# A change to a kernel

A Trainium2 kernel in raw Bass. Each change is traced through the code before it is run; then its result is given, and at the end why.

## The inputs

From the reference program:

~~~python
kernel_name = 'mk_macaron_d1_jaxref_r8_c54fbb'
_drawn_inputs = setup_inputs
def setup_inputs(seed: int=0):
    np.random.seed(seed)
    _w = jnp.asarray
    def _L0_attn_setup():
        import jax, jax.numpy as jnp
        import numpy as np
        key = jax.random.key(seed)
        ks = jax.random.split(key, 5)
        B, T, D = (4, 512, 128)
        x = jax.random.normal(ks[0], (B, T, D), dtype=jnp.float32)
        Wqkv = jax.random.normal(ks[1], (D, 3 * D), dtype=jnp.float32) * D ** (-0.5)
        bqkv = jax.random.normal(ks[2], (3 * D,), dtype=jnp.float32) * 0.02
        Wout = jax.random.normal(ks[3], (D, D), dtype=jnp.float32) * D ** (-0.5)
        bout = jax.random.normal(ks[4], (D,), dtype=jnp.float32) * 0.02
        return {'x': x, 'Wqkv': Wqkv, 'bqkv': bqkv, 'Wout': Wout, 'bout': bout}
    _L0_attn_in = _L0_attn_setup()
    def _L0_ffn_setup():
        import jax, jax.numpy as jnp
        import numpy as np
        N_EMBD = 128
        NUM_EXPERTS = 8
        TOP_K = 2
        D_FF = 4 * N_EMBD
        B, S = (4, 256)
        key = jax.random.key(seed)
        ks = jax.random.split(key, 7)
        scale = lambda fan_in: 1.0 / np.sqrt(fan_in)
        x = jax.random.normal(ks[0], (B, S, N_EMBD), dtype=jnp.float32)
        W_router = jax.random.normal(ks[1], (N_EMBD, NUM_EXPERTS), dtype=jnp.float32) * scale(N_EMBD)
        b_router = jnp.zeros((NUM_EXPERTS,), dtype=jnp.float32)
        W1 = jax.random.normal(ks[2], (NUM_EXPERTS, N_EMBD, D_FF), dtype=jnp.float32) * scale(N_EMBD)
        b1 = jnp.zeros((NUM_EXPERTS, D_FF), dtype=jnp.float32)
        W2 = jax.random.normal(ks[3], (NUM_EXPERTS, D_FF, N_EMBD), dtype=jnp.float32) * scale(D_FF)
        b2 = jnpp = jnp.zeros((NUM_EXPERTS, N_EMBD), dtype=jnp.float32)
        return {'x': x, 'W_router': W_router, 'b_router': b_router, 'W1': W1, 'b1': b1, 'W2': W2, 'b2': b2}
    _L0_ffn_in = _L0_ffn_setup()
    _d = {'L0_attn_x': _L0_attn_in['x'], 'L0_attn_Wqkv': _L0_attn_in['Wqkv'], 'L0_attn_bqkv': _L0_attn_in['bqkv'], 'L0_attn_Wout': _L0_attn_in['Wout'], 'L0_attn_bout': _L0_attn_in['bout'], 'L0_ffn_W_router': _L0_ffn_in['W_router'], 'L0_ffn_b_router': _L0_ffn_in['b_router'], 'L0_ffn_W1': _L0_ffn_in['W1'], 'L0_ffn_b1': _L0_ffn_in['b1'], 'L0_ffn_W2': _L0_ffn_in['W2'], 'L0_ffn_b2': _L0_ffn_in['b2']}
    _x0 = _d['L0_attn_x']
    _d['L0_attn_x'] = jax.random.normal(jax.random.fold_in(jax.random.key(seed), 1), (4, 512, 128), dtype=_x0.dtype)
    del _x0
    return _d
def setup_inputs(seed=0):
    import zlib
    import numpy as np
    out = dict(_drawn_inputs(seed))
    spreads = {'L0_ffn_b_router': (0.0, 0.1), 'L0_ffn_b1': (0.0, 0.1), 'L0_ffn_b2': (0.0, 0.1)}
    factors = {'L0_attn_bqkv': 2.812}
    for name, (base, spread) in spreads.items():
        noise = np.random.default_rng([zlib.crc32(name.encode()), seed]).standard_normal(out[name].shape)
        drawn = base * np.exp(spread * noise) if base else spread * noise
        out[name] = jnp.asarray(drawn.astype(out[name].dtype))
    for name, factor in factors.items():
        out[name] = (out[name] * factor).astype(out[name].dtype)
    return out
~~~

## The kernel

This version passes the check below.

~~~python
from contextlib import ExitStack
import concourse.bass as bass
from concourse import mybir
P = 128
F32 = mybir.dt.float32
F16 = mybir.dt.float16
I32 = mybir.dt.int32
ALU = mybir.AluOpType
ACT = mybir.ActivationFunctionType
AX_X = mybir.AxisListType.X
EPS = 1e-5
W1_SCALE = 16.0
W2_SCALE = 64.0
HALVED = 0.5 / (W1_SCALE * W2_SCALE)
FAR = -3.0e38
UNITS = [(0, (0,)), (0, (1, 2)), (0, (3,)), (1, (0,)), (1, (1,)), (1, (2,)), (1, (3,))]
def macaron(nc, x, w_qkv, b_qkv, w_out, b_out, w_router, b_router, w1, b1, w2, b2, out):
    BATCH, SEQ, D = x.shape
    E, _, FF = w1.shape
    CH = FF // P
    TB = SEQ // P
    NT = BATCH * TB
    LAYERS = 2
    GROUP = TB * D
    AHEAD = 2
    HALF = E // 2
    assert D == P
    U = len(UNITS)
    tiles = [E + (2 * SEQ * len(bs) - E) // P for _, bs in UNITS]
    first = [sum(tiles[:u]) for u in range(U + 1)]
    MAXT = max(tiles)
    KMAX = max(len(bs) for _, bs in UNITS) * TB
    unit_of = {(l, b): u for u, (l, bs) in enumerate(UNITS) for b in bs}
    units_in = [sum(l == k for l, _ in UNITS) for k in range(LAYERS)]
    ROUTE_LEN, PICK_LEN, ATT_LEN = 11, 7, 27
    route0 = {0: 0, 1: 12, 2: 18, 3: 27}
    pick = {0: 11, 1: 29, 2: 39}
    weight_at = {(g, c): 19 + 8 * g + c for g in range(2) for c in range(CH)}
    begin = {0: 34}
    for u in range(1, U):
        begin[u] = begin[u - 1] + 2 * tiles[u - 1]
    GAP = 18
    att = {}
    for l, bs in UNITS[:units_in[0]]:
        u = unit_of[(0, bs[0])]
        done = begin[u] + 2 * tiles[u] + 4
        for n, b in enumerate(bs):
            att[b] = max(done + GAP + 14 * n, att[b - 1] + 14 if b else 0)
    route1 = {b: att[b] + ATT_LEN for b in range(BATCH)}
    for u in range(units_in[0], U):
        pick[u] = route1[UNITS[u][1][-1]] + ROUTE_LEN
        ready = pick[u] + PICK_LEN
        if ready + 1 > begin[u]:
            late = ready + 1 - begin[u]
            for k in range(u, U):
                begin[k] += late + late % 2
    spread = max(pick[u] for u in range(U)) + 8
    final = {}
    for u in range(units_in[0], U):
        for n, b in enumerate(UNITS[u][1]):
            final[b] = max(begin[u] + 2 * tiles[u] + 4 + GAP + 8 * n, spread + 2, final[b - 1] + 5 if b else 0)
    share0 = pick[units_in[0] - 1] + PICK_LEN
    share1 = spread
    TICKS = max(final.values()) + 8
    up_at = {begin[u] + 2 * j: (u, j) for u in range(U) for j in range(tiles[u])}
    down_at = {begin[u] + 2 * j + 2 * AHEAD + 1: (u, j) for u in range(U) for j in range(tiles[u])}
    def due(n, starts, k):
        return [i for i, t in starts.items() if n - t == k]
    x_v = x.rearrange("b (p j) d -> b p j d", j=TB)
    out_v = out.rearrange("b (p j) d -> b p j d", j=TB)
    ROOMS = 2
    room_tiles = [max(tiles[u] for u in range(U) if u % ROOMS == r) for r in range(ROOMS)]
    x_rows = [nc.dram_tensor(f"x_rows{r}", (room_tiles[r] * P, 2 * D), F16, kind="Internal").ap() for r in range(ROOMS)]
    y_rows = [nc.dram_tensor(f"y_rows{u}", (tiles[u] * P, D), F32, kind="Internal").ap() for u in range(U)]
    with ExitStack() as ctx:
        def sb(name, shape, dt=F32):
            return ctx.enter_context(nc.sbuf_tensor(name, shape, dt))
        def sem(name):
            return ctx.enter_context(nc.semaphore(name))
        bank = [ctx.enter_context(nc.psum_tensor(f"bank{i}", [P, 512], F32)) for i in range(8)]
        up_ps = bank[0:3]
        down_ps = bank[3]
        ps_a, ps_b, ps_c, ps_d = bank[4:8]
        res = sb("res", [P, NT, D])
        ident = sb("ident", [P, P])
        before16 = sb("before16", [P, P], F16)
        ones16 = sb("ones16", [P, P], F16)
        ones = sb("ones", [P, 1])
        ones_e = sb("ones_e", [P, E, E])
        before_e = sb("before_e", [P, E, E])
        prio = sb("prio", [P, E])
        iota_tile = sb("iota_tile", [P, MAXT])
        steps = sb("steps", [P, KMAX])
        pick2 = sb("pick2", [P, P], F16)
        w1_raw = sb("w1_raw", [P, E, FF])
        w2_raw = sb("w2_raw", [P, E, CH, D])
        w1_s = [[sb(f"w1_s{h}{c}", [P, E * P], F16) for c in range(CH)] for h in range(2)]
        w2_s = [sb(f"w2_s{c}", [P, E * 2 * D], F16) for c in range(CH)]
        wr = sb("wr", [P, E])
        wr_top = sb("wr_top", [P, E])
        b_r = sb("b_r", [P, E])
        wqkv = sb("wqkv", [P, 3 * D])
        wqkv_top = sb("wqkv_top", [P, 3 * D])
        wout = sb("wout", [P, D])
        b_o = sb("b_o", [P, D])
        b2_raw = sb("b2_raw", [64, E * D])
        b2_s = sb("b2_s", [P, E * D], F16)
        nought = sb("nought", [P, 2 * D], F16)
        R4 = LAYERS * BATCH * TB
        stats = sb("stats", [P, R4, 6])
        mv = sb("mv", [P, R4, 2])
        sq = sb("sq", [P, R4])
        root = sb("root", [P, R4])
        rstd = sb("rstd", [P, R4])
        shift = sb("shift", [P, R4])
        xn = sb("xn", [P, 2, TB, D])
        x_s = sb("x_s", [P, NT, 2, D], F16)
        xnT = sb("xnT", [P, 2, GROUP])
        lg = sb("lg", [P, NT, E])
        t0 = sb("t0", [P, NT, E])
        t1 = sb("t1", [P, NT, E])
        t2 = sb("t2", [P, E, E])
        t3 = sb("t3", [P, MAXT, E - 1])
        t4 = sb("t4", [P, E, KMAX])
        t5 = sb("t5", [P, 2, NT, E])
        top = sb("top", [P, 2, NT])
        pr = sb("pr", [P, NT])
        oh = sb("oh", [P, 2, NT, E])
        mask16 = sb("mask16", [P, NT, E], F16)
        til = sb("til", [P, E])
        start_t = sb("start_t", [P, E])
        base = sb("base", [P, NT, E])
        slot_f = sb("slot_f", [P, 2, NT])
        eid_f = sb("eid_f", [P, MAXT])
        slot_i = sb("slot_i", [P, LAYERS, 2, NT], I32)
        eid = sb("eid", [P, U, MAXT], I32)
        dlt = sb("dlt", [P, LAYERS, NT])
        ex = sb("ex", [P, LAYERS, NT])
        den = sb("den", [P, NT])
        wgt = sb("wgt", [P, LAYERS, 2, NT])
        xT = [sb(f"xT{i}", [P, 2, MAXT * P], F16) for i in range(3)]
        h_s = sb("h_s", [P, 3, 2, FF], F16)
        y_sb = [sb(f"y_sb{i}", [P, MAXT, D]) for i in range(2)]
        pairs = sb("pairs", [P, E * FF])
        assert E * FF >= 8 * GROUP
        w1_top = pairs[:, :].rearrange("p (e f) -> p e f", e=E)
        part, kxv, v_sb, res_b = (pairs[:, 2 * k * GROUP:2 * (k + 1) * GROUP].rearrange("p (b t d) -> p b t d", b=2, t=TB)
                                  for k in range(4))
        k_sq = sb("k_sq", [P, 2 * TB, D])
        wout_b = sb("wout_b", [P, 2, D])
        kv_sum = sb("kv_sum", [P, BATCH])
        a_mv = sb("a_mv", [P, NT, 2])
        a_stats = sb("a_stats", [P, NT, 6])
        a_sq = sb("a_sq", [P, 3, NT])
        a_root = sb("a_root", [P, 3, NT])
        a_rstd = sb("a_rstd", [P, 3, NT])
        a_shift = sb("a_shift", [P, NT])
        assert E * FF >= 8 * GROUP and E * CH * D >= 2 * BATCH * GROUP
        w1_room = w1_raw[:, :, :].rearrange("p e f -> p (e f)")
        w2_room = w2_raw[:, :, :, :].rearrange("p e c d -> p (e c d)")
        a_xn = w1_room[:, 0:2 * GROUP].rearrange("p (b t d) -> p b t d", b=2, t=TB)
        a_xT = w1_room[:, 2 * GROUP:4 * GROUP].rearrange("p (b n) -> p b n", b=2)
        q32 = w1_room[:, 4 * GROUP:6 * GROUP].rearrange("p (b n) -> p b n", b=2)
        q_sq = w1_room[:, 6 * GROUP:8 * GROUP].rearrange("p (b n) -> p b n", b=2)
        back = w2_room[:, 0:2 * BATCH * GROUP].rearrange("p (b c t d) -> p b c t d", b=BATCH, c=2, t=TB)
        x_in = [sem(f"x_in{b}") for b in range(BATCH)]
        wr_in = sem("wr_in")
        br_in = sem("br_in")
        qkv_in = sem("qkv_in")
        bq_in = sem("bq_in")
        wo_in = sem("wo_in")
        b2_in = sem("b2_in")
        w1_in = [sem(f"w1_in{g}") for g in range(2)]
        w2_in = [sem(f"w2_in{g}") for g in range(2)]
        b1_in = [sem(f"b1_in{g}") for g in range(2)]
        consts = sem("consts")
        x_blank = [sem(f"x_blank{r}") for r in range(ROOMS)]
        wr_ok = sem("wr_ok")
        qkv_less = sem("qkv_less")
        w1_less = sem("w1_less")
        a_one = sem("a_one")
        w1_hi = sem("w1_hi")
        w1_lo = sem("w1_lo")
        w2_hi = sem("w2_hi")
        w2_lo = sem("w2_lo")
        b2_hi = sem("b2_hi")
        b2_ok = sem("b2_ok")
        r_var = sem("r_var")
        r_dev = sem("r_dev")
        r_s = sem("r_s")
        r_xn = sem("r_xn")
        r_hi = sem("r_hi")
        r_lo = sem("r_lo")
        r_T = sem("r_T")
        r_xT = sem("r_xT")
        r_lg = sem("r_lg")
        r_lgc = sem("r_lgc")
        r_mask = sem("r_mask")
        r_dlt = sem("r_dlt")
        r_pre = sem("r_pre")
        r_base = sem("r_base")
        r_slot = sem("r_slot")
        r_eid = sem("r_eid")
        r_ex = sem("r_ex")
        s_done = [sem(f"s_done{u}") for u in range(U)]
        CHUNK = 5
        x_ld = [[sem(f"x_ld{i}_{c}") for c in range((MAXT + CHUNK - 1) // CHUNK)] for i in range(3)]
        e_up = sem("e_up")
        e_hi = sem("e_hi")
        e_lo = sem("e_lo")
        e_down = sem("e_down")
        e_y = sem("e_y")
        y_st = [sem(f"y_st{u}") for u in range(U)]
        c_got = [sem(f"c_got{b}") for b in range(BATCH)]
        c_part = sem("c_part")
        c_done = sem("c_done")
        a_var = sem("a_var")
        a_dev = sem("a_dev")
        a_s = sem("a_s")
        a_rb = sem("a_rb")
        a_n = sem("a_n")
        a_T = sem("a_T")
        a_xTc = sem("a_xTc")
        a_kvm = sem("a_kvm")
        a_q = sem("a_q")
        a_v = sem("a_v")
        a_kxv = sem("a_kxv")
        a_kk = sem("a_kk")
        a_rk = sem("a_rk")
        a_qe = sem("a_qe")
        a_p = sem("a_p")
        a_sum = sem("a_sum")
        a_rq = sem("a_rq")
        a_w = sem("a_w")
        a_y = sem("a_y")
        a_res = sem("a_res")
        chain = sem("chain")
        out_st = sem("out_st")
        def order(l, b):
            return l * BATCH + b
        def cols(l, b):
            return slice(order(l, b) * TB, order(l, b) * TB + TB)
        def span(u):
            bs = UNITS[u][1]
            return slice(bs[0] * TB, (bs[-1] + 1) * TB)
        def chunks(u):
            return [(k, min(k + CHUNK, tiles[u])) for k in range(0, tiles[u], CHUNK)]
        def stores(u):
            return (tiles[u] + 1) // 2
        block = ctx.enter_context(nc.Block())
        @block.sync
        def _(sp):
            def row(ap):
                return ap.rearrange("(a n) -> a n", a=1)
            def load_x(b):
                sp.dma_start(res[:, b * TB:(b + 1) * TB, :], x_v[b]).then_inc(x_in[b], 16)
            def load_up(g):
                es = slice(g * HALF, (g + 1) * HALF)
                sp.dma_start(w1_raw[:, es, :], w1[es].rearrange("e d f -> d e f")).then_inc(w1_in[g], 16)
                sp.dma_start(w1_top[:, es, :], w1[es, 0:1, :].rearrange("e a f -> a e f").to_broadcast((P, HALF, FF))).then_inc(w1_in[g], 16)
            def load_down(g):
                for e in range(g * HALF, (g + 1) * HALF):
                    sp.dma_start(w2_raw[:, e, :, :], w2[e].rearrange("(c p) d -> p c d", p=P)).then_inc(w2_in[g], 16)
            def load_blank(r):
                if r == 0:
                    sp.wait_ge(consts, 1)
                sp.dma_start(x_rows[r].rearrange("(p j) d -> p j d", p=P),
                             nought[:, :].unsqueeze(1).to_broadcast((P, room_tiles[r], 2 * D))).then_inc(x_blank[r], 16)
            def load_b1(g):
                es = slice(g * HALF, (g + 1) * HALF)
                sp.wait_ge(w1_less, g + 1)
                sp.dma_start(w1_raw[0:1, es, :], b1[es].rearrange("(a e) f -> a e f", a=1)).then_inc(b1_in[g], 16)
            load_x(0)
            sp.dma_start(wr[:, :], w_router).then_inc(wr_in, 16)
            sp.dma_start(wr_top[:, :], w_router[0:1, :].to_broadcast((P, E))).then_inc(wr_in, 16)
            sp.dma_start(b_r[:, :], row(b_router).to_broadcast((P, E))).then_inc(br_in, 16)
            load_up(0)
            load_x(1)
            load_down(0)
            load_blank(0)
            load_x(2)
            load_b1(0)
            for half in (0, 32):
                sp.dma_start(b2_raw[half:half + 1, :], b2.rearrange("(a e) d -> a (e d)", a=1)).then_inc(b2_in, 16)
            load_up(1)
            load_x(3)
            load_down(1)
            load_blank(1)
            sp.dma_start(wqkv[:, :], w_qkv).then_inc(qkv_in, 16)
            sp.dma_start(wqkv_top[:, :], w_qkv[0:1, :].to_broadcast((P, 3 * D))).then_inc(qkv_in, 16)
            sp.dma_start(wout[:, :], w_out).then_inc(wo_in, 16)
            sp.dma_start(b_o[:, :], row(b_out).to_broadcast((P, D))).then_inc(wo_in, 16)
            load_b1(1)
            sp.wait_ge(qkv_less, 1)
            sp.dma_start(wqkv[0:1, :], row(b_qkv)).then_inc(bq_in, 16)
            def load_sorted(u):
                sp.wait_ge(s_done[u], 16 * 2 * TB * len(UNITS[u][1]))
                if u >= 3:
                    sp.wait_ge(e_up, first[u - 2])
                for c, (k, m) in enumerate(chunks(u)):
                    sp.dma_start_transpose(xT[u % 3][:, :, k * P:m * P], x_rows[u % ROOMS][k * P:m * P, :]).then_inc(x_ld[u % 3][c], 16)
            def store_rows(u, k, m):
                sp.wait_ge(e_y, first[u] + m)
                sp.dma_start(y_rows[u][k * P:m * P, :].rearrange("(j p) d -> p j d", p=P), y_sb[u % 2][:, k:m, :]).then_inc(y_st[u], 16)
            def store_out(b):
                sp.wait_ge(c_done, order(1, b) + 1)
                sp.dma_start(out_v[b], res[:, b * TB:(b + 1) * TB, :]).then_inc(out_st, 16)
            for n in range(TICKS):
                for u in due(n, begin, -2):
                    load_sorted(u)
                if n in down_at:
                    u, j = down_at[n]
                    if j % 2 or j == tiles[u] - 1:
                        store_rows(u, j - j % 2, j + 1)
                for b in due(n, final, 5):
                    store_out(b)
            sp.wait_ge(out_st, 16 * BATCH)
        @block.gpsimd
        def _(pool):
            g = nc.gpsimd
            g.memset(nought[:, :], 0.0).then_inc(consts, 1)
            g.memset(ident[:, :], 0.0).then_inc(consts, 1)
            g.memset(xn[:, :, :, 0:1], 1.0).then_inc(consts, 1)
            g.memset(ones16[:, :], 1.0).then_inc(consts, 1)
            g.memset(ones[:, :], 1.0).then_inc(consts, 1)
            g.memset(ones_e[:, :, :], 1.0).then_inc(consts, 1)
            pool.wait_ge(consts, 6)
            g.affine_select(out=ident[:, :], in_=ident[:, :], compare_op=ALU.not_equal, fill=1.0, base=0,
                            pattern=[[-1, P]], channel_multiplier=1).then_inc(consts, 1)
            g.affine_select(out=before16[:, :], in_=ones16[:, :], compare_op=ALU.is_gt, fill=0.0, base=0,
                            pattern=[[1, P]], channel_multiplier=-1).then_inc(consts, 1)
            g.affine_select(out=before_e[:, :, :], in_=ones_e[:, :, :], compare_op=ALU.is_gt, fill=0.0, base=0,
                            pattern=[[1, E], [-1, E]], channel_multiplier=0).then_inc(consts, 1)
            g.iota(iota_tile[:, :], [[1, MAXT]], base=0, channel_multiplier=0,
                   allow_small_or_imprecise_dtypes=True).then_inc(consts, 1)
            g.iota(prio[:, :], [[-1, E]], base=E, channel_multiplier=0,
                   allow_small_or_imprecise_dtypes=True).then_inc(consts, 1)
            g.iota(steps[:, :], [[P, KMAX]], base=0, channel_multiplier=0,
                   allow_small_or_imprecise_dtypes=True).then_inc(consts, 1)
            pool.wait_ge(consts, 12)
            g.memset(steps[:, 0:1], -1.0).then_inc(consts, 1)
            g.memset(b2_raw[:, :], 0.0).then_inc(consts, 1)
            g.memset(b2_s[:, :], 0.0).then_inc(consts, 1)
            g.memset(pick2[:, :], 0.0).then_inc(consts, 1)
            pool.wait_ge(consts, 16)
            g.memset(pick2[0:1, :], W1_SCALE * W2_SCALE / 16.0).then_inc(consts, 1)
            pool.wait_ge(consts, 17)
            g.memset(pick2[32:33, :], W1_SCALE * W2_SCALE / 16.0).then_inc(consts, 1)
            def weight_up_less(g_):
                pool.wait_ge(w1_in[g_], 32)
                for e in range(g_ * HALF, (g_ + 1) * HALF):
                    r = g.tensor_tensor(w1_raw[:, e, :], w1_raw[:, e, :], w1_top[:, e, :], ALU.subtract)
                r.then_inc(w1_less, 1)
            def carry_one():
                pool.wait_ge(w1_lo, 2 * CH)
                g.memset(a_xn[:, :, :, 0:1], 1.0).then_inc(a_one, 1)
            def scatter(u):
                l, bs = UNITS[u]
                pool.wait_ge(r_lo, order(l, bs[-1]) + 1)
                pool.wait_ge(r_slot, u + 1)
                if u < ROOMS:
                    pool.wait_ge(x_blank[u], 16)
                else:
                    for c in range(len(chunks(u - ROOMS))):
                        pool.wait_ge(x_ld[(u - ROOMS) % 3][c], 16 * ((u - ROOMS) // 3 + 1))
                for t in range(bs[0] * TB, (bs[-1] + 1) * TB):
                    for c in range(2):
                        g.indirect_dma_start(x_rows[u % ROOMS], bass.IndirectOffsetOnAxis(ap=slot_i[:, l, c, t:t + 1], axis=0),
                                             x_s[:, t, :, :].rearrange("p h d -> p (h d)"), None,
                                             bounds_check=tiles[u] * P - 1, oob_is_err=False).then_inc(s_done[u], 16)
            def gather(u):
                l, bs = UNITS[u]
                pool.wait_ge(y_st[u], 16 * stores(u))
                for b in bs:
                    if l:
                        pool.wait_ge(c_done, order(0, b) + 1)
                    else:
                        pool.wait_ge(w2_lo, 2 * CH)
                    for t in range(TB):
                        for c in range(2):
                            g.indirect_dma_start(back[:, b, c, t, :], None, y_rows[u],
                                                 bass.IndirectOffsetOnAxis(ap=slot_i[:, l, c, b * TB + t:b * TB + t + 1], axis=0)
                                                 ).then_inc(c_got[b], 16)
            pool.wait_ge(consts, 18)
            weight_up_less(0)
            for n in range(TICKS):
                for u in due(n, pick, PICK_LEN):
                    scatter(u)
                    if u == 0:
                        weight_up_less(1)
                    if u == 1:
                        carry_one()
                for u in range(U):
                    if n == begin[u] + 2 * tiles[u] + 5:
                        gather(u)
        @block.scalar
        def _(act):
            s = nc.scalar
            def weight_hi(g, c):
                if c == 0:
                    act.wait_ge(b1_in[g], 16)
                es = slice(g * HALF, (g + 1) * HALF)
                s.activation(w1_s[0][c][:, :].rearrange("p (e f) -> p e f", e=E)[:, es, :], w1_raw[:, es, c * P:(c + 1) * P],
                             ACT.Copy, scale=W1_SCALE).then_inc(w1_hi, 1)
                if c == 0:
                    act.wait_ge(w2_in[g], 16 * HALF)
                s.activation(w2_s[c][:, :].rearrange("p (e h d) -> p e h d", e=E, h=2)[:, es, 0, :], w2_raw[:, es, c, :],
                             ACT.Copy, scale=W2_SCALE).then_inc(w2_hi, 1)
            def split_b2():
                act.wait_ge(b2_in, 32)
                act.wait_ge(consts, 18)
                s.activation(b2_s[0:33, :], b2_raw[0:33, :], ACT.Copy, scale=16.0).then_inc(b2_hi, 1)
            def route_root(l, b):
                act.wait_ge(r_var, order(l, b) + 1)
                s.activation(root[:, cols(l, b)], sq[:, cols(l, b)], ACT.Sqrt).then_inc(r_dev, 1)
            def route_norm(l, b, t):
                i = order(l, b)
                if t == 0:
                    act.wait_ge(r_s, i + 1)
                    if i >= 2:
                        act.wait_ge(r_T, i - 1)
                        act.wait_ge(r_lo, i - 1)
                for k in (t, t + 1):
                    r = s.activation(xn[:, i % 2, k, 1:D], res[:, b * TB + k, 1:D], ACT.Identity,
                                     scale=rstd[:, i * TB + k:i * TB + k + 1], bias=shift[:, i * TB + k:i * TB + k + 1])
                if t:
                    r.then_inc(r_xn, 1)
            def route_hi(l, b):
                i = order(l, b)
                act.wait_ge(r_xn, i + 1)
                if l:
                    act.wait_ge(s_done[unit_of[(0, b)]], 16 * 2 * TB * len(UNITS[unit_of[(0, b)]][1]))
                s.activation(x_s[:, b * TB:(b + 1) * TB, 0, :], xn[:, i % 2, :, :], ACT.Copy).then_inc(r_hi, 1)
            def route_xT(l, b):
                i = order(l, b)
                act.wait_ge(r_T, i + 1)
                if i >= 2:
                    act.wait_ge(r_lg, i - 1)
                s.activation(xnT[:, i % 2, :], ps_d[:, :], ACT.Copy).then_inc(r_xT, 1)
            def shares(l):
                act.wait_ge(r_dlt, sum(units_in[:l + 1]))
                s.activation(ex[:, l, :], dlt[:, l, :], ACT.Exp).then_inc(r_ex, 1)
            def hidden(u, j):
                q = first[u] + j
                act.wait_ge(e_up, q + 1)
                if q >= 3:
                    act.wait_ge(e_down, q - 2)
                s.activation(h_s[:, q % 3, 0, :], up_ps[q % 3][:, :], ACT.Relu).then_inc(e_hi, 1)
            def att_root(b):
                act.wait_ge(a_var, b + 1)
                s.activation(a_root[:, 0, b * TB:(b + 1) * TB], a_sq[:, 0, b * TB:(b + 1) * TB], ACT.Sqrt).then_inc(a_dev, 1)
            def att_norm(b, t):
                if t == 0:
                    act.wait_ge(a_s, b + 1)
                    if b >= 2:
                        act.wait_ge(a_T, b - 1)
                    elif b == 0:
                        act.wait_ge(a_one, 1)
                for k in (t, t + 1):
                    i = b * TB + k
                    r = s.activation(a_xn[:, b % 2, k, 1:D], res[:, i, 1:D], ACT.Identity,
                                     scale=a_rstd[:, 0, i:i + 1], bias=a_shift[:, i:i + 1])
                if t:
                    r.then_inc(a_n, 1)
            def att_xT(b):
                act.wait_ge(a_T, b + 1)
                if b >= 2:
                    act.wait_ge(a_q, b - 1)
                s.activation(a_xT[:, b % 2, :], ps_a[:, :], ACT.Copy).then_inc(a_xTc, 1)
            def att_v(b, h):
                act.wait_ge(a_kvm, 2 * b + h + 1)
                if b >= 2:
                    act.wait_ge(a_kxv, 2 * (b - 2) + h + 1)
                s.activation(v_sb[:, b % 2, 2 * h:2 * h + 2, :],
                             (ps_b, ps_c)[h][:, :].rearrange("p (t n) -> p t n", t=2)[:, :, D:2 * D], ACT.Copy).then_inc(a_v, 1)
            def att_kk(b, h):
                if b >= 2:
                    act.wait_ge(a_kk, 2 * b - 2)
                for t in (2 * h, 2 * h + 1):
                    act.wait_ge(a_kxv, 2 * b + h + 1)
                    r = s.activation(k_sq[:, (b % 2) * TB + t, :], (ps_b, ps_c)[h][:, (t % 2) * 2 * D:(t % 2) * 2 * D + D], ACT.Square,
                                     accum_out=a_sq[:, 1, b * TB + t:b * TB + t + 1])
                r.then_inc(a_kk, 1)
            def att_rk(b):
                act.wait_ge(a_kk, 2 * b + 2)
                s.activation(a_root[:, 1, b * TB:(b + 1) * TB], a_sq[:, 1, b * TB:(b + 1) * TB], ACT.Sqrt).then_inc(a_rk, 1)
            def att_q(b):
                act.wait_ge(a_q, b + 1)
                if b >= 2:
                    act.wait_ge(a_y, b - 1)
                s.activation(q32[:, b % 2, :], ps_a[:, :], ACT.Copy).then_inc(a_qe, 1)
            def att_qq(b):
                s.activation(q_sq[:, b % 2, :], ps_a[:, :], ACT.Square).then_inc(a_qe, 1)
            def att_rq(b):
                act.wait_ge(a_sum, b + 1)
                s.activation(a_root[:, 2, b * TB:(b + 1) * TB], ps_b[:, 0:TB], ACT.Sqrt).then_inc(a_rq, 1)
            for n in range(TICKS):
                for l, starts in ((0, route0), (1, route1)):
                    for b in due(n, starts, 3):
                        route_root(l, b)
                    for b in due(n, starts, 5):
                        route_norm(l, b, 0)
                    for b in due(n, starts, 6):
                        route_norm(l, b, 2)
                    for b in due(n, starts, 7):
                        route_hi(l, b)
                    for b in due(n, starts, 8):
                        route_xT(l, b)
                for g, c in due(n, weight_at, 0):
                    weight_hi(g, c)
                    if (g, c) == (0, CH - 1):
                        split_b2()
                for b in due(n, att, 8):
                    att_root(b)
                for b in due(n, att, 10):
                    att_norm(b, 0)
                for b in due(n, att, 11):
                    att_norm(b, 2)
                for b in due(n, att, 13):
                    att_xT(b)
                for b in due(n, att, 15):
                    att_v(b, 0)
                for b in due(n, att, 16):
                    att_v(b, 1)
                for b in due(n, att, 17):
                    att_q(b)
                for b in due(n, att, 18):
                    att_qq(b)
                    att_kk(b, 0)
                for b in due(n, att, 19):
                    att_kk(b, 1)
                for b in due(n, att, 20):
                    att_rk(b)
                for b in due(n, att, 22):
                    att_rq(b)
                if n == share0:
                    shares(0)
                if n == share1:
                    shares(1)
                if n in up_at:
                    hidden(*up_at[n])
        @block.vector
        def _(dve):
            v = nc.vector
            count = [0]
            def link(ins):
                count[0] += 1
                ins.then_inc(chain, 1)
                dve.wait_ge(chain, count[0])
            def fold_router():
                dve.wait_ge(wr_in, 32)
                v.tensor_tensor(wr[:, :], wr[:, :], wr_top[:, :], ALU.subtract).then_inc(wr_ok, 1)
            def fold_qkv():
                dve.wait_ge(qkv_in, 32)
                v.tensor_tensor(wqkv[:, :], wqkv[:, :], wqkv_top[:, :], ALU.subtract).then_inc(qkv_less, 1)
            def weight_lo(g, c):
                es = slice(g * HALF, (g + 1) * HALF)
                dve.wait_ge(w1_hi, g * CH + c + 1)
                hi, lo = (w1_s[h][c][:, :].rearrange("p (e f) -> p e f", e=E)[:, es, :] for h in range(2))
                v.scalar_tensor_tensor(out=lo, in0=w1_raw[:, es, c * P:(c + 1) * P], scalar=W1_SCALE, in1=hi,
                                       op0=ALU.mult, op1=ALU.subtract).then_inc(w1_lo, 1)
                dve.wait_ge(w2_hi, g * CH + c + 1)
                hi, lo = (w2_s[c][:, :].rearrange("p (e h d) -> p e h d", e=E, h=2)[:, es, h, :] for h in range(2))
                v.scalar_tensor_tensor(out=lo, in0=w2_raw[:, es, c, :], scalar=W2_SCALE, in1=hi,
                                       op0=ALU.mult, op1=ALU.subtract).then_inc(w2_lo, 1)
            def split_b2():
                dve.wait_ge(b2_hi, 1)
                v.scalar_tensor_tensor(out=b2_s[32:33, :], in0=b2_raw[32:33, :], scalar=16.0, in1=b2_s[32:33, :],
                                       op0=ALU.mult, op1=ALU.subtract).then_inc(b2_ok, 1)
            def route_stats(l, b):
                if l == 0:
                    dve.wait_ge(x_in[b], 16)
                i = order(l, b)
                for t in range(TB):
                    r = v.bn_stats(stats[:, i * TB + t, :], res[:, b * TB + t, :])
                link(r)
            def route_var(l, b):
                i = order(l, b)
                for t in range(TB):
                    r = v.bn_aggr(mv[:, i * TB + t, :], stats[:, i * TB + t, :])
                link(r)
                v.tensor_scalar(sq[:, cols(l, b)], mv[:, cols(l, b), 1], EPS, None, ALU.add).then_inc(r_var, 1)
            def route_scale(l, b):
                c = cols(l, b)
                dve.wait_ge(r_dev, order(l, b) + 1)
                link(v.reciprocal(rstd[:, c], root[:, c]))
                v.scalar_tensor_tensor(out=shift[:, c], in0=mv[:, c, 0], scalar=-1.0, in1=rstd[:, c],
                                       op0=ALU.mult, op1=ALU.mult).then_inc(r_s, 1)
            def route_lo(l, b):
                i = order(l, b)
                tt = slice(b * TB, (b + 1) * TB)
                dve.wait_ge(r_hi, i + 1)
                v.tensor_tensor(x_s[:, tt, 1, :], xn[:, i % 2, :, :], x_s[:, tt, 0, :], ALU.subtract).then_inc(r_lo, 1)
            def route_logits(l, b):
                dve.wait_ge(r_lg, order(l, b) + 1)
                if l == 0 and b == 0:
                    dve.wait_ge(br_in, 16)
                v.tensor_tensor(lg[:, b * TB:(b + 1) * TB, :], ps_d[:, 0:TB * E].rearrange("p (t e) -> p t e", e=E),
                                b_r[:, :].unsqueeze(1).to_broadcast((P, TB, E)), ALU.add).then_inc(r_lgc, 1)
            def choose(u, c):
                l, bs = UNITS[u]
                tt = span(u)
                N = len(bs) * TB
                pri = prio[:, :].unsqueeze(1).to_broadcast((P, N, E))
                if c == 0:
                    dve.wait_ge(r_lgc, order(l, bs[-1]) + 1)
                else:
                    link(v.scalar_tensor_tensor(out=lg[:, tt, :], in0=oh[:, 0, tt, :], scalar=FAR, in1=lg[:, tt, :],
                                                op0=ALU.mult, op1=ALU.add))
                link(v.tensor_reduce(top[:, c, tt], lg[:, tt, :], AX_X, ALU.max))
                link(v.tensor_tensor(t0[:, tt, :], lg[:, tt, :], top[:, c, tt].unsqueeze(2).to_broadcast((P, N, E)), ALU.is_equal))
                link(v.tensor_tensor(t1[:, tt, :], t0[:, tt, :], pri, ALU.mult))
                link(v.tensor_reduce(pr[:, tt], t1[:, tt, :], AX_X, ALU.max))
                link(v.tensor_tensor(oh[:, c, tt, :], pri, pr[:, tt].unsqueeze(2).to_broadcast((P, N, E)), ALU.is_equal))
            def choose_end(u):
                l, bs = UNITS[u]
                tt = span(u)
                if u:
                    dve.wait_ge(r_pre, u)
                v.tensor_tensor(mask16[:, tt, :], oh[:, 0, tt, :], oh[:, 1, tt, :], ALU.add).then_inc(r_mask, 1)
                v.tensor_tensor(dlt[:, l, tt], top[:, 1, tt], top[:, 0, tt], ALU.subtract).then_inc(r_dlt, 1)
            def place(u):
                l, bs = UNITS[u]
                tt = span(u)
                N = len(bs) * TB
                dve.wait_ge(r_pre, u + 1)
                pre = ps_d[:, 64:64 + (N + 1) * E].rearrange("p (t e) -> p t e", e=E)
                link(v.tensor_tensor(t4[:, :, 0:N], pre[:, N, :].unsqueeze(2).to_broadcast((P, E, N)),
                                     steps[:, 0:N].unsqueeze(1).to_broadcast((P, E, N)), ALU.is_gt))
                link(v.tensor_reduce(til[:, :], t4[:, :, 0:N], AX_X, ALU.add))
                link(v.tensor_tensor(t2[:, :, :], before_e[:, :, :], til[:, :].unsqueeze(1).to_broadcast((P, E, E)), ALU.mult))
                link(v.tensor_reduce(start_t[:, :], t2[:, :, :], AX_X, ALU.add))
                v.scalar_tensor_tensor(out=base[:, tt, :], in0=start_t[:, :].unsqueeze(1).to_broadcast((P, N, E)), scalar=float(P),
                                       in1=pre[:, 0:N, :], op0=ALU.mult, op1=ALU.add).then_inc(r_base, 1)
            def place_slots(u):
                l, bs = UNITS[u]
                tt = span(u)
                N = len(bs) * TB
                dve.wait_ge(r_base, u + 1)
                link(v.tensor_tensor(t5[:, :, tt, :], oh[:, :, tt, :], base[:, tt, :].unsqueeze(1).to_broadcast((P, 2, N, E)), ALU.mult))
                link(v.tensor_reduce(slot_f[:, :, tt], t5[:, :, tt, :], AX_X, ALU.add))
                v.tensor_copy(slot_i[:, l, :, tt], slot_f[:, :, tt]).then_inc(r_slot, 1)
            def place_experts(u):
                n = tiles[u]
                link(v.tensor_tensor(t3[0:1, 0:n, :], iota_tile[0:1, 0:n].unsqueeze(2).to_broadcast((1, n, E - 1)),
                                     start_t[0:1, 1:E].unsqueeze(1).to_broadcast((1, n, E - 1)), ALU.is_ge))
                link(v.tensor_reduce(eid_f[0:1, 0:n], t3[0:1, 0:n, :], AX_X, ALU.add))
                v.tensor_scalar(eid[0:1, u, 0:n], eid_f[0:1, 0:n], float(P), None, ALU.mult).then_inc(r_eid, 1)
            def weights(l):
                dve.wait_ge(r_ex, l + 1)
                link(v.tensor_scalar(den[:, :], ex[:, l, :], 1.0, None, ALU.add))
                link(v.reciprocal(den[:, :], den[:, :]))
                v.tensor_scalar(wgt[:, l, 0, :], den[:, :], HALVED, None, ALU.mult)
                link(v.scalar_tensor_tensor(out=wgt[:, l, 1, :], in0=den[:, :], scalar=HALVED, in1=ex[:, l, :],
                                            op0=ALU.mult, op1=ALU.mult))
            def residual(u, j):
                q = first[u] + j
                dve.wait_ge(e_hi, q + 1)
                v.scalar_tensor_tensor(out=h_s[:, q % 3, 1, :], in0=up_ps[q % 3][:, :], scalar=0.0, in1=h_s[:, q % 3, 0, :],
                                       op0=ALU.max, op1=ALU.subtract).then_inc(e_lo, 1)
            def expert_out(u, j):
                q = first[u] + j
                dve.wait_ge(e_down, q + 1)
                if u >= 2:
                    dve.wait_ge(y_st[u - 2], 16 * stores(u - 2))
                v.tensor_reduce(y_sb[u % 2][:, j, :], down_ps[:, 0:2 * D].rearrange("p (h d) -> p d h", h=2), AX_X, ALU.add).then_inc(e_y, 1)
            def combine_first(l, b, h):
                i = order(l, b)
                if h == 0:
                    dve.wait_ge(c_got[b], 16 * 2 * TB * (l + 1))
                for t in (2 * h, 2 * h + 1):
                    k = b * TB + t
                    r = v.scalar_tensor_tensor(out=part[:, i % 2, t, :], in0=back[:, b, 0, t, :], scalar=wgt[:, l, 0, k:k + 1],
                                               in1=res[:, k, :], op0=ALU.mult, op1=ALU.add)
                if h:
                    r.then_inc(c_part, 1)
            def combine_second(l, b, h):
                i = order(l, b)
                if h == 0:
                    dve.wait_ge(c_part, i + 1)
                for t in (2 * h, 2 * h + 1):
                    k = b * TB + t
                    r = v.scalar_tensor_tensor(out=res[:, k, :], in0=back[:, b, 1, t, :], scalar=wgt[:, l, 1, k:k + 1],
                                               in1=part[:, i % 2, t, :], op0=ALU.mult, op1=ALU.add)
                if h:
                    r.then_inc(c_done, 1)
            def att_stats(b):
                dve.wait_ge(c_done, b + 1)
                for t in range(TB):
                    r = v.bn_stats(a_stats[:, b * TB + t, :], res[:, b * TB + t, :])
                link(r)
            def att_var(b):
                c = slice(b * TB, (b + 1) * TB)
                for t in range(TB):
                    r = v.bn_aggr(a_mv[:, b * TB + t, :], a_stats[:, b * TB + t, :])
                link(r)
                v.tensor_scalar(a_sq[:, 0, c], a_mv[:, c, 1], EPS, None, ALU.add).then_inc(a_var, 1)
            def att_scale(b):
                c = slice(b * TB, (b + 1) * TB)
                dve.wait_ge(a_dev, b + 1)
                link(v.reciprocal(a_rstd[:, 0, c], a_root[:, 0, c]))
                v.scalar_tensor_tensor(out=a_shift[:, c], in0=a_mv[:, c, 0], scalar=-1.0, in1=a_rstd[:, 0, c],
                                       op0=ALU.mult, op1=ALU.mult).then_inc(a_s, 1)
            def att_bias(b):
                if b == 0:
                    dve.wait_ge(wo_in, 32)
                v.tensor_tensor(res_b[:, b % 2, :, :], res[:, b * TB:(b + 1) * TB, :],
                                b_o[:, :].unsqueeze(1).to_broadcast((P, TB, D)), ALU.add).then_inc(a_rb, 1)
            def att_kxv(b, h):
                dve.wait_ge(a_v, 2 * b + h + 1)
                if b >= 2:
                    dve.wait_ge(a_sum, b - 1)
                v.tensor_tensor(kxv[:, b % 2, 2 * h:2 * h + 2, :],
                                (ps_b, ps_c)[h][:, :].rearrange("p (t n) -> p t n", t=2)[:, :, 0:D],
                                v_sb[:, b % 2, 2 * h:2 * h + 2, :], ALU.mult).then_inc(a_kxv, 1)
            def att_inverse(b):
                dve.wait_ge(a_rk, b + 1)
                v.reciprocal(a_rstd[:, 1, b * TB:(b + 1) * TB], a_root[:, 1, b * TB:(b + 1) * TB]).then_inc(a_p, 1)
            def att_weight(b):
                dve.wait_ge(a_rq, b + 1)
                if b >= 2:
                    dve.wait_ge(a_y, b - 1)
                link(v.tensor_copy(kv_sum[:, b:b + 1], ps_b[:, 64:65]))
                v.reciprocal(a_rstd[:, 2, b * TB:(b + 1) * TB], a_root[:, 2, b * TB:(b + 1) * TB])
                v.tensor_scalar(wout_b[:, b % 2, :], wout[:, :], kv_sum[:, b:b + 1], None, ALU.mult).then_inc(a_w, 1)
            def att_out(b, h):
                if h == 0:
                    dve.wait_ge(a_y, b + 1)
                    dve.wait_ge(a_rb, b + 1)
                    dve.wait_ge(a_w, b + 1)
                for t in (2 * h, 2 * h + 1):
                    k = b * TB + t
                    r = v.scalar_tensor_tensor(out=res[:, k, :], in0=ps_c[:, t * D:(t + 1) * D], scalar=a_rstd[:, 2, k:k + 1],
                                               in1=res_b[:, b % 2, t, :], op0=ALU.mult, op1=ALU.add)
                if h:
                    r.then_inc(a_res, 1)
                    dve.wait_ge(a_res, b + 1)
            fold_router()
            dve.wait_ge(consts, 18)
            for n in range(TICKS):
                for l, starts in ((0, route0), (1, route1)):
                    for b in due(n, starts, 0):
                        route_stats(l, b)
                    for b in due(n, starts, 2):
                        route_var(l, b)
                    for b in due(n, starts, 4):
                        route_scale(l, b)
                    for b in due(n, starts, 8):
                        route_lo(l, b)
                    for b in due(n, starts, 10):
                        route_logits(l, b)
                for u in due(n, pick, 0):
                    choose(u, 0)
                for u in due(n, pick, 1):
                    choose(u, 1)
                for u in due(n, pick, 2):
                    choose_end(u)
                for u in due(n, pick, 4):
                    place(u)
                for u in due(n, pick, 5):
                    place_slots(u)
                for u in due(n, pick, 6):
                    place_experts(u)
                if n == share0 + 1:
                    weights(0)
                if n == share1 + 1:
                    weights(1)
                for g, c in due(n, weight_at, 0):
                    weight_lo(g, c)
                    if (g, c) == (0, CH - 1):
                        split_b2()
                    if (g, c) == (1, CH - 1):
                        fold_qkv()
                for l, starts in ((0, att), (1, final)):
                    for k in range(2):
                        for b in due(n, starts, k):
                            combine_first(l, b, k)
                        for b in due(n, starts, k + 2):
                            combine_second(l, b, k)
                for b in due(n, att, 4):
                    att_stats(b)
                for b in due(n, att, 6):
                    att_var(b)
                for b in due(n, att, 9):
                    att_scale(b)
                for b in due(n, att, 11):
                    att_bias(b)
                for b in due(n, att, 16):
                    att_kxv(b, 0)
                for b in due(n, att, 17):
                    att_kxv(b, 1)
                for b in due(n, att, 20):
                    att_inverse(b)
                for b in due(n, att, 23):
                    att_weight(b)
                for b in due(n, att, 25):
                    att_out(b, 0)
                for b in due(n, att, 26):
                    att_out(b, 1)
                if n in up_at:
                    residual(*up_at[n])
                if n in down_at:
                    expert_out(*down_at[n])
        @block.tensor
        def _(pe):
            mm = nc.tensor.matmul
            def route_turn(l, b):
                i = order(l, b)
                u = unit_of[(l, b)]
                pe.wait_ge(r_xn, i + 1)
                if i:
                    pe.wait_ge(r_lgc, i)
                else:
                    pe.wait_ge(consts, 18)
                if u:
                    pe.wait_ge(r_base, u)
                for t in range(TB):
                    r = nc.tensor.transpose(ps_d[:, t * P:(t + 1) * P], xn[:, i % 2, t, :], ident[:, :])
                r.then_inc(r_T, 1)
            def route_logits(l, b):
                i = order(l, b)
                if i == 0:
                    pe.wait_ge(wr_ok, 1)
                pe.wait_ge(r_xT, i + 1)
                for t in range(TB):
                    r = mm(ps_d[:, t * E:(t + 1) * E], xnT[:, i % 2, t * P:(t + 1) * P], wr[:, :], start=True, stop=True)
                r.then_inc(r_lg, 1)
            def count_up(u):
                N = len(UNITS[u][1]) * TB
                pe.wait_ge(r_mask, u + 1)
                m = mask16[:, span(u), :].rearrange("p t e -> p (t e)")
                o = ps_d[:, 64:64 + (N + 1) * E]
                mm(o[:, 0:N * E], before16[:, :], m, start=True, stop=False, skip_group_check=True)
                for k in range(1, N + 1):
                    r = mm(o[:, k * E:(N + 1) * E], ones16[:, :], m[:, 0:(N + 1 - k) * E], start=False, stop=(k == N), skip_group_check=True)
                r.then_inc(r_pre, 1)
            def load_experts(u):
                pe.wait_ge(r_eid, u + 1)
                out_e = []
                for j in range(0, tiles[u], 16):
                    out_e += nc.values_load_multi_w_load_instructions(
                        eid[0:1, u, j:min(j + 16, tiles[u])], engines=(mybir.EngineType.PE,), min_val=0, max_val=(E - 1) * P,
                        skip_runtime_bounds_check_because="an expert is a count of at most E - 1 starts, and P times that")[1]
                return out_e
            def product_up(u, j, e):
                q = first[u] + j
                if u == 0 and j in (0, HALF):
                    pe.wait_ge(w1_lo, CH * (1 + j // HALF))
                for c, (k, m) in enumerate(chunks(u)):
                    if j == k:
                        pe.wait_ge(x_ld[u % 3][c], 16 * (u // 3 + 1))
                x_hi, x_lo = xT[u % 3][:, 0, j * P:(j + 1) * P], xT[u % 3][:, 1, j * P:(j + 1) * P]
                for c in range(CH):
                    o = up_ps[q % 3][:, c * P:(c + 1) * P]
                    hi, lo = (w1_s[h][c][:, bass.ds(e, P)] for h in range(2))
                    mm(o, hi, x_hi, start=True, stop=False)
                    mm(o, hi, x_lo, start=False, stop=False)
                    r = mm(o, lo, x_hi, start=False, stop=True)
                r.then_inc(e_up, 1)
            def product_down(u, j, e):
                q = first[u] + j
                if u == 0 and j in (0, HALF):
                    pe.wait_ge(w2_lo, CH * (1 + j // HALF))
                if q == 0:
                    pe.wait_ge(b2_ok, 1)
                    pe.wait_ge(e_lo, 1)
                else:
                    pe.wait_ge(e_y, q)
                for c in range(CH):
                    w = w2_s[c][:, bass.ds(2 * e, 2 * D)]
                    mm(down_ps[:, 0:2 * D], h_s[:, q % 3, 0, c * P:(c + 1) * P], w, start=(c == 0), stop=False, skip_group_check=True)
                    mm(down_ps[:, 0:D], h_s[:, q % 3, 1, c * P:(c + 1) * P], w2_s[c][:, bass.ds(2 * e, D)], start=False, stop=False,
                       skip_group_check=True)
                mm(down_ps[:, 0:D], pick2[:, :], b2_s[:, bass.ds(e, D)], start=False, stop=True, skip_group_check=True).then_inc(e_down, 1)
            def att_turn(b):
                pe.wait_ge(a_n, b + 1)
                if b:
                    pe.wait_ge(a_qe, 2 * b)
                for t in range(TB):
                    r = nc.tensor.transpose(ps_a[:, t * P:(t + 1) * P], a_xn[:, b % 2, t, :], ident[:, :])
                r.then_inc(a_T, 1)
            def att_kv(b, h):
                if h == 0:
                    pe.wait_ge(a_xTc, b + 1)
                    if b:
                        pe.wait_ge(a_res, b)
                    else:
                        pe.wait_ge(bq_in, 16)
                for t in (2 * h, 2 * h + 1):
                    r = mm((ps_b, ps_c)[h][:, (t % 2) * 2 * D:(t % 2 + 1) * 2 * D], a_xT[:, b % 2, t * P:(t + 1) * P], wqkv[:, D:3 * D],
                           start=True, stop=True)
                r.then_inc(a_kvm, 1)
            def att_query(b):
                mm(ps_a[:, :], wqkv[:, 0:D], a_xT[:, b % 2, :], start=True, stop=True).then_inc(a_q, 1)
            def att_sums(b):
                pe.wait_ge(a_kk, 2 * b + 2)
                pe.wait_ge(a_qe, 2 * b + 2)
                for t in range(TB):
                    mm(ps_b[:, t:t + 1], q_sq[:, b % 2, t * P:(t + 1) * P], ones[:, :], start=True, stop=True)
                pe.wait_ge(a_p, b + 1)
                for t in range(TB):
                    r = mm(ps_b[:, 64:65], kxv[:, b % 2, t, :], a_rstd[:, 1, b * TB + t:b * TB + t + 1], start=(t == 0), stop=(t == TB - 1))
                r.then_inc(a_sum, 1)
            def att_project(b):
                pe.wait_ge(a_w, b + 1)
                for t in range(TB):
                    r = mm(ps_c[:, t * D:(t + 1) * D], q32[:, b % 2, t * P:(t + 1) * P], wout_b[:, b % 2, :], start=True, stop=True)
                r.then_inc(a_y, 1)
            e_of = {}
            for n in range(TICKS):
                for l, starts in ((0, route0), (1, route1)):
                    for b in due(n, starts, 7):
                        route_turn(l, b)
                    for b in due(n, starts, 9):
                        route_logits(l, b)
                for u in due(n, pick, 3):
                    count_up(u)
                for b in due(n, att, 12):
                    att_turn(b)
                for h in range(2):
                    for b in due(n, att, 14 + h):
                        att_kv(b, h)
                for b in due(n, att, 16):
                    att_query(b)
                for b in due(n, att, 21):
                    att_sums(b)
                for b in due(n, att, 24):
                    att_project(b)
                for u in due(n, begin, 0):
                    e_of[u] = load_experts(u)
                if n in up_at:
                    u, j = up_at[n]
                    product_up(u, j, e_of[u][j])
                if n in down_at:
                    u, j = down_at[n]
                    product_down(u, j, e_of[u][j])
_INS = ['L0_attn_x', 'L0_attn_Wqkv', 'L0_attn_bqkv', 'L0_attn_Wout', 'L0_attn_bout', 'L0_ffn_W_router',
        'L0_ffn_b_router', 'L0_ffn_W1', 'L0_ffn_b1', 'L0_ffn_W2', 'L0_ffn_b2']
def kernel(**inputs):
    import numpy as _np
    import concourse.bacc as _bacc
    from concourse import mybir as _mybir
    from concourse.bass_utils import run_bass_kernel_spmd as _run
    nc = _bacc.Bacc("TRN2", target_bir_lowering=False, num_devices=1)
    arrays, args = {}, []
    for name in _INS:
        a = _np.ascontiguousarray(inputs[name])
        arrays[f"in_{name}"] = a
        args.append(nc.dram_tensor(f"in_{name}", a.shape, _mybir.dt.from_np(a.dtype), kind="ExternalInput").ap())
    args.append(nc.dram_tensor("out_0", inputs['L0_attn_x'].shape, _mybir.dt.float32, kind="ExternalOutput").ap())
    macaron(nc, *args)
    r = _run(nc, [arrays], core_ids=[0])
    return r.results[0]["out_0"]
~~~

## The check

Each version is built for the chip and then run in the instruction-level simulator with its race detector on. The run must end, and the outputs must be finite and agree with the reference within bounds. A version can fail by a data race, a semaphore race, a deadlock, NaN or inf, wrong values, a read of memory that it has not written, or a refusal by the build. The simulator fills memory that was never written with NaN and refuses most reads of bytes that still belong to an earlier tile.

## Change 1, to the kernel above

~~~diff
--- before.py
+++ after.py
@@ -13,7 +13,7 @@
 W2_SCALE = 64.0
 HALVED = 0.5 / (W1_SCALE * W2_SCALE)
 FAR = -3.0e38
-UNITS = [(0, (0,)), (0, (1, 2)), (0, (3,)), (1, (0,)), (1, (1,)), (1, (2,)), (1, (3,))]
+UNITS = [(0, (0,)), (0, (1,)), (0, (2, 3)), (1, (0,)), (1, (1,)), (1, (2,)), (1, (3,))]
 def macaron(nc, x, w_qkv, b_qkv, w_out, b_out, w_router, b_router, w1, b1, w2, b2, out):
     BATCH, SEQ, D = x.shape
     E, _, FF = w1.shape
@@ -33,8 +33,8 @@
     unit_of = {(l, b): u for u, (l, bs) in enumerate(UNITS) for b in bs}
     units_in = [sum(l == k for l, _ in UNITS) for k in range(LAYERS)]
     ROUTE_LEN, PICK_LEN, ATT_LEN = 11, 7, 27
-    route0 = {0: 0, 1: 12, 2: 18, 3: 27}
-    pick = {0: 11, 1: 29, 2: 39}
+    route0 = {0: 0, 1: 12, 2: 21, 3: 27}
+    pick = {0: 11, 1: 23, 2: 39}
     weight_at = {(g, c): 19 + 8 * g + c for g in range(2) for c in range(CH)}
     begin = {0: 34}
     for u in range(1, U):
~~~

### Trace

1. Diff, in order. Hunk 1 regroups `UNITS`: the two-batch unit moves from index 1 (batches 1, 2) to index 2 (batches 2, 3). That changes `tiles`, `first`, `room_tiles`, `unit_of`, `chunks`, `stores`, `begin`, `att`, `route1` and `final`. Hunk 2 moves `route0[2]` from 18 to 21 and `pick[1]` from 29 to 23; it touches ps_d and the r_* semaphores.

2. Numbers. A single unit has 8 + 1016//128 = 15 tiles, a double 8 + 2040//128 = 23. `tiles` = 15,15,23,15,15,15,15 and `first` = 0,15,30,53,68,83,98,113. MAXT 23 and KMAX 8 are unchanged, so SBUF does not grow. Room 0 becomes 23 tiles and room 1 becomes 15.
   `begin` = 34, 64, 94, 140, 170, then unit 5 is pushed. `att` = 86, 116, max(162,130) = 162, 176. `route1` = 113, 143, 189, 203. `pick[3..6]` = 124, 154, 200, 214. Unit 5 has ready 207, late 8, so begin[5] = 208 and begin[6] = 238. `spread` = 222, `final` = 224, 229, 260, 290, TICKS 298; the last store is at 295.

3. Can `choose(1, 0)` at tick 23 run before its logits? `route_logits(0,1)` on DVE is at 12+10 = 22, and `dve.wait_ge(r_lgc, order(l, bs[-1]) + 1)` asks for 2, exactly batch 1. For unit 2 it asks for 4, reached at 37, before pick 39. Both selections see their own logits.

4. ps_d between routing and counting. PE order: turn(1) 19, logits(1) 21, count_up(1) 26, turn(2) 28, logits(2) 30, turn(3) 34, logits(3) 36, count_up(2) 42. Could turn(2) overwrite the counts that place(1) is reading at 27? unit_of[(0,2)] is now 2, so `pe.wait_ge(r_base, u)` waits for 2, which place(1) posts with its last read of `pre`. Its earlier read is closed by `link`. count_up(1) follows r_mask 2, which follows r_lgc 2, so the logits have been read. count_up(2) has N = 8 and uses columns 64:136, inside the bank; its start matmul clears bits once, and column group 64..71 of the product is first written by the k = N matmul.

5. Possible cycle in the early ticks? DVE tick 25 (`route_scale(0,2)`) needs ACT tick 24, which needs r_var 3 from DVE 23. PE 28 needs DVE 27, whose first action is `route_stats(0,3)` on x_in[3]; SP issues that load after only w1_less 1. ACT 27 `weight_hi(1,0)` needs b1_in[1], hence w1_less 2, which Pool posts after scatter(0) at 18. Pool tick 30 does scatter(1), needing r_slot 2 from DVE 28, then `carry_one` needing w1_lo 8 from DVE 30; neither DVE tick needs that Pool work. The waits point backwards.

6. Rooms. scatter(2) now writes 23 tiles into x_rows[0]. Who wrote tiles 15..22? `load_blank` copies `room_tiles[r]` = 23 tiles, and scatter(0) already waited `x_blank[0]` on Pool. scatter(2) itself waits x_ld[0][0..2] ≥ 16, so unit 0's reads have ended. scatter(4) waits the five chunks of x_ld[2] before reusing room 0. Every row loaded is written.

7. x_ld counts. Slot 2 has five chunks for unit 2 and three for unit 5; chunks 0..2 reach 32 only on unit 5, which waits 16*(5//3+1) = 32. SP issues unit 5's loads after e_up ≥ first[3] = 53, that is after unit 2's loads were consumed. Slot 1 gives 16 and 32 for units 1 and 4. No wait can be met by the wrong load.

8. y buffers. Unit 2 fills y_sb[0][0:23], sized MAXT, after y_st[0] ≥ 128. Its stores number 12 = (23+1)//2, matching the eleven pairs plus j = 22. Unit 4 waits y_st[2] ≥ 192. gather(2) at 145 follows the last store at 143.

9. Late ticks. SP 206 `load_sorted(5)` waits scatter(5) at Pool 207; before it Pool runs gather(4) at 205, needing SP's store at 203. scatter(5) needs r_slot 6 from DVE 205 and r_lo 7 from 197. Then PE 208. Turn(1,3) at 210 needs r_base 6 from place(5) at 204. Attention 2 and 3 are 14 ticks apart: kv(3) at 190 waits a_res 3, posted at 188; turn(3) waits a_qe 6, posted by 180. Combine(2) at 162 and combine(3) at 176 have c_got from gather(2).

10. Shares: `shares(0)` at 46 needs r_dlt 3 from tick 41; `shares(1)` at 222 needs 7 from 216, and weights(1) at 223 precedes the first final at 224.

11. Weighing: no unordered access, miscount or cycle was found. The riskiest new access is turn(0,2) over unit 1's counts in ps_d, closed by `pe.wait_ge(r_base, u)` with u = 2. The forecast is a pass.

Verdict before the run: it passes the check (chance of passing: 93 in 100).

### Result

The version failed with a data race.

~~~text
RaceCondition: Single-core race (core 0)
READ(h_s) without proper synchronization with prior op WRITE(h_s) which is DVE instruction #556, but this READ is only synchronized with DVE instructions through #555.
Prior Instruction I-2382 : DVE TensorScalarPtr wait:S[e_hi]>=84 out=[dt.float16@h_s_set+2560:[[3072, 128], [1, 512]]] in=[dt.float32@bank2_set:[[512, 128], [1, 512]], 0, dt.float16@h_s_set+2048:[[3072, 128], [1, 512]]] op0=AluOpType.max reverse0=False op1=AluOpType.subtract reverse1=False apply_transpose=False is_tensor_scalar_addr=False is_scalar_tensor_tensor=True is_tensor_tensor_scan=False negate_second_output=False  update:S[e_lo]++1
Current Instruction I-7527 :  PE Matmult out=[dt.float32@bank3_set:[[512, 128], [1, 128]]] in=[dt.float16@w2_s0_set:R[PE_tmp_7524][[2048, 128], [1, 128]], dt.float16@h_s_set+2560:[[3072, 128], [1, 128]]] start_tensor_calc=False stop_tensor_calc=False tile_size=(128, 128) tile_position=(0, 0) 
~~~

## Trying a fix

The message's DVE write, wait `e_hi` >= 84, is `residual` for q = 83, the first tile of unit 5, into `h_s` slot 2. The PE read of `h_s`+2560 is the low-half matmul of `product_down`. Beyond q = 0 that function waits only `e_y` >= q, posted by `expert_out(q - 1)`. With adjacent units that follows `residual(q)`. With the regrouped `UNITS` line unit 4 starts at 170 and unit 5 at 208: `expert_out` for q = 82 runs at DVE tick 203, `residual` for 83 at 208, so PE tick 213 has no wait covering it. `product_up` for q = 86 at tick 214 would likewise overwrite bank 2 unguarded. A repair can supply `e_lo` >= q + 1 before the down product; there it closes both, for any gap.

~~~diff
--- before.py
+++ after.py
@@ -864,7 +864,7 @@
                 if q == 0:
                     pe.wait_ge(b2_ok, 1)
-                    pe.wait_ge(e_lo, 1)
                 else:
                     pe.wait_ge(e_y, q)
+                pe.wait_ge(e_lo, q + 1)
                 for c in range(CH):
                     w = w2_s[c][:, bass.ds(2 * e, 2 * D)]
~~~

Each down product now follows its own `residual`, and the later `product_up` into the same bank follows it on PE. No cycle appears: PE at tick T + 5 waits for DVE at T, which needs PE only at T. Later `e_lo` increments come from DVE after the counted ones, so the count is not ambiguous. `e_y` still guards `down_ps`. The remaining risk is a second reliance on adjacent units, at ticks 208 to 298; the slots, rooms and stores recounted there hold. Chance of passing: 92 in 100.

The patched version passed the check.

The run confirms that the race is gone and that no other fault shows; the patched version was not run on a chip. The wait cures the fault and gives up no part of the change or of its overlap: after a unit's first tile `e_y` already covers it. A wait at `j == 0` would also do. "waits only `e_y` >= q" overlooks `pe.wait_ge(w2_lo, CH * (1 + j // HALF))`, met also at q = 4.

## Why change 1 failed

A wait on one semaphore stands for another write of the same engine only if that engine issues the write first. Within a unit, and across back-to-back units, `residual` comes 3 ticks before the `expert_out` whose count PE waits for; a gap of four ticks or more between units reverses the two.

The first kernel has such a gap too: unit 4 starts at 178, and the last `expert_out` of unit 3 is at 173. There `att_sums(3)`, at PE tick 183 before `product_down` of tile (4, 0), waits for `a_p` 4 from DVE tick 182, which follows that residual. The change moves the gap to a place where nothing of the kind stands. The Trainium skill's architecture page calls unsynchronised concurrent access to the same memory a real hazard, so a chip can read a stale low half.

The trace in hindsight. No step visited the read of `h_s` in `product_down`. Step 2 found the decisive number, "unit 5 has ready 207, late 8, so begin[5] = 208", and did not ask which waits relied on units following 2·tiles apart. Step 9 listed waits around ticks 203 to 210 but asked only whether each would be posted in time, and step 11 concluded "no unordered access" without tracing `e_lo`.

The code showed it: `e_lo` is incremented by every residual, yet in the failing version PE waits on it only in `pe.wait_ge(e_lo, 1)` for q = 0. Setting the two entries `down_at` for (4, 14) and `up_at` for (5, 0) side by side shows the order reversed. The patched version waits for `e_lo` at every tile.

Step 4 is wrong in a detail: for N = 8 the last column group of the product, 64..71, is first written by the k = 1 matmul, whose output spans `k * E:(N + 1) * E`, not by k = N. That does not affect the result. Step 5 is also inexact in saying that SP issues the x_in[3] load "after only w1_less 1": `load_blank(0)` has waited for `consts` 1 before it, which Pool's first memset posts, so no cycle follows.

To carry over. When a schedule change opens or moves a gap between units, recheck each wait that stands for another read or write only through issue order on another engine, such as `e_y` standing for `e_lo`, at the first tile after the gap.
